# A change to a kernel

A Trainium2 kernel in raw Bass. Each change is traced through the code before it is run; then its result is given, and at the end why.

## The inputs

From the reference program:

~~~python
kernel_name = 'mk_vit_tower_d1_tok_img1024_r4_f1b3a9'
~~~

The reference program's inputs, by name, type and shape:

~~~text
x: float32 [32, 3, 96, 96]
L0_tok_W: float32 [256, 768]
L0_tok_b: float32 [256]
L0_tok_class_token: float32 [1, 1, 256]
L0_tok_pos_embedding: float32 [1, 37, 256]
L0_attn_ln1_w: float32 [256]
L0_attn_ln1_b: float32 [256]
L0_attn_q_w: float32 [256, 256]
L0_attn_q_b: float32 [256]
L0_attn_k_w: float32 [256, 256]
L0_attn_k_b: float32 [256]
L0_attn_v_w: float32 [256, 256]
L0_attn_v_b: float32 [256]
L0_attn_o_w: float32 [256, 256]
L0_attn_o_b: float32 [256]
L0_attn_ln2_w: float32 [256]
L0_attn_ln2_b: float32 [256]
L0_attn_fc_w: float32 [1024, 256]
L0_attn_fc_b: float32 [1024]
L0_attn_proj_w: float32 [256, 1024]
L0_attn_proj_b: float32 [256]
L0_ffn_gate_w: float32 [16, 256]
L0_ffn_Wg: float32 [16, 1024, 256]
L0_ffn_Wu: float32 [16, 1024, 256]
L0_ffn_Wd: float32 [16, 256, 1024]
L0_ffn_Sg: float32 [512, 256]
L0_ffn_Su: float32 [512, 256]
L0_ffn_Sd: float32 [256, 512]
~~~

## The kernel

This version passes the check below. Parts that the changes do not touch are left out, as marked.

~~~python
from contextlib import ExitStack
import numpy as np
import concourse.bass as bass
from concourse import mybir
P = 128
IMAGES, GRID, PATCH_K = 32, 36, 768
SEQ = GRID + 1
T = IMAGES * SEQ
TILES = -(-T // P)
TP = TILES * P
D = 256
KC = D // P
TKC = PATCH_K // P
H, HD = 16, 16
HH = H // 2
MLP = 1024
MC = MLP // P
E = 16
C = int(T * 2.0 / E)
HC = C // 2
HR = -(-HC // 16) * 16
SH = 512
SC = SH // P
ROW = D + E
BASE = SEQ + 2
BITS = 30
WAYS = 8
RBITS = 3
ROUNDS = BITS // RBITS
NOWHERE = 4096.0
PAIRS = MC // 2
WGU = 2 * KC * MLP
WEX = WGU + MC * D
# ... lines 34 to 37 left out
SPLIT = 256.0
XSPLIT = 64.0
PSPLIT = 16.0
SPLIT_TILES = range(2, 4)
HALVES = 8
# ... lines 43 to 48 left out
K_CHUNK = 2 * P
K_PART = K_CHUNK + TILES * E
# ... lines 51 to 54 left out
KCOLS = K_STEP + ROUNDS
F32 = mybir.dt.float32
BF16 = mybir.dt.bfloat16
F16 = mybir.dt.float16
# ... lines 59 to 63 left out
class Step:
    def __init__(self, i, c):
        self.i, self.c, self.par = i, c, c % 2
    @property
    def n(self):
        return self.i * 2 + self.c
    @property
    def half(self):
        return self.i + self.c // 2
    def off(self, k):
        return Step(self.i, self.c + k)
    def times(self, per, plus):
        return self.i * (2 * per) + (self.c * per + plus)
def vit_tower(nc, patches, sel, wtok, base, wqkv, bias, wo, wfc, wproj, cols, gate,
              wsh, wsd, wex, consts, out):
    with ExitStack() as ctx:
        def sb(name, shape, dt=F32):
            return ctx.enter_context(nc.sbuf_tensor(name, shape, dt))
        def sem(name):
            return ctx.enter_context(nc.semaphore(name))
        bank = [ctx.enter_context(nc.psum_tensor(f"bank{n}", [P, 512], F32)) for n in range(8)]
# ... lines 85 to 89 left out
        ps_logit, ps_count, ps_prefix, ps_slot = bank[0], bank[1], bank[0], bank[0][:, 320:320 + 4 * E]
        def ps_tok(t):
            return bank[7 if t % 2 and t < TILES - 1 else 0]
        def ps_shared(j):
            return bank[(3, 2)[j % 2]] if j < EARLY else bank[(3, 2, 5, 6)[j % 4]]
# ... lines 95 to 99 left out
        kst = sb("kst", [P, KCOLS])
# ... lines 101 to 115 left out
        wsh_s = sb("wsh_s", [P, KC, 2 * SH])
        wsd_s = sb("wsd_s", [P, SC, D])
        wex_s = [sb(f"wex_s{b}", [P, WEX]) for b in range(2)]
        patch_s = [sb(f"patch_s{b}", [P, TKC, P]) for b in range(2)]
        h_all = sb("h_all", [P, TILES, D])
        x_all = sb("x_all", [P, TILES, D])
# ... lines 122 to 147 left out
        yT = sb("yT", [P, KC, TP])
# ... lines 149 to 160 left out
        gef = sb("gef", [P, 2, TILES, E])
        pos = sb("pos", [P, TILES, E])
        pos2 = sb("pos2", [P, TILES, E])
        pos_b = sb("pos_b", [P, TILES, E], BF16)
        iota_b = sb("iota_b", [P, HC], BF16)
        cgt = sb("cgt", [P, E])
        late16, n_hot, n_dig = late[:].bitcast(BF16), TILES * 2 * HC, TILES * E * 4
        onehot = [late16[:, b * n_hot:(b + 1) * n_hot].rearrange("p (t e c) -> p t e c", e=2, c=HC) for b in range(2)]
        digits = late16[:, 2 * n_hot:2 * n_hot + n_dig].rearrange("p (t e k) -> p t e k", e=E, k=4)
# ... lines 170 to 180 stand in the diff
                     for i, t in enumerate(SPLIT_TILES)}
        taken1 = KC * 2 * SH
        def place1(n):
            nonlocal taken1
            taken1 += n
            assert taken1 <= WEX
            return wex_s[1][:, taken1 - n:taken1]
        wtok16 = [place1(ntok // 2).bitcast(F16).rearrange("p (k n) -> p k n", k=TKC) for _ in range(2)]
        patch16 = {}
        for i, t in enumerate(SPLIT_TILES):
            lo = nfc + (len(SPLIT_TILES) + i) * npatch
            patch16[t] = [wex_s[0][:, lo + b * npatch // 2:lo + (b + 1) * npatch // 2].bitcast(F16)
# ... lines 193 to 199 left out
        def w16(par, part, piece):
            if par == 0:
                return as16((wfc_s, wproj_s)[part])[:, piece * n16:(piece + 1) * n16]
            if part == 0:
                return as16(wsh_s)[:, piece * n16:(piece + 1) * n16]
            if piece < 6:
                return as16(wtok_s)[:, piece * n16:(piece + 1) * n16]
            return as16(wqkv_s)[:, (piece - 6) * n16:(piece - 5) * n16]
# ... lines 208 to 225 left out
        w_in = {n: sem(f"in_{n}") for n in ("bias", "consts", "tok", "qkv", "o", "proj", "moe")}
# ... lines 227 to 234 left out
        gu_in = [sem(f"gu_in{b}") for b in range(2)]
# ... lines 236 to 254 left out
        proj_done, hx_made, h2_made = sem("proj_done"), sem("hx_made"), sem("h2_made")
        f_stats, f_rstd, y_made = sem("f_stats"), sem("f_rstd"), sem("y_made")
        y_turned, yT_made = sem("y_turned"), sem("yT_made")
        v_passed, a_passed, p_passed = sem("v_passed"), sem("a_passed"), sem("p_passed")
# ... lines 259 to 262 left out
        cmp_made, counted = sem("cmp_made"), sem("counted")
        cut_turned = sem("cut_turned")
        split_made, prefixed = sem("split_made"), sem("prefixed")
# ... lines 266 to 271 stand in the diff
        xhi_made, xlo_made = sem("xhi_made"), sem("xlo_made")
        x_turned, xgT_made = sem("x_turned"), sem("xgT_made")
# ... lines 274 to 280 stand in the diff
        width = lambda lo: min(SPAN, T - lo)
        rows_of = lambda t: min(P, T - t * P)
# ... lines 283 to 295 stand in the diff
                sp.dma_start(patch_s[s.par][:], patches[s.n]).then_inc(late_in[s.par], 16)
            third = lambda c: slice(c * CHUNK, (c + 1) * CHUNK)
            half = TKC // 2
            marks = sel.bitcast(BF16)
            sp.dma_start(base_s[:], base).then_inc(w_in["tok"], 16)
            sp.dma_start(wtok_s[:, third(0), :], wtok[:, third(0), :]).then_inc(first_in[0], 16)
            sp.dma_start(patch_s[0][:, third(1), :], patches[0, :, third(1), :]).then_inc(first_in[1], 16)
            sp.dma_start(wtok_s[:, third(2), :], wtok[:, third(2), :]).then_inc(first_in[2], 16)
            sp.dma_start(sel16[:, 0:2 * P], marks[:, 0:2 * P]).then_inc(marks_in[0], 16)
            sp.wait_ge(base_made, 5)
            for q in range(1, 3):
                sp.dma_start(base16[q * BASE:(q + 1) * BASE, :], base_part[:, q, :]).then_inc(base_in, 16)
            sp.wait_ge(bias_made, 5)
            sp.dma_start(parts.rearrange("n (p j) -> p n j", p=P), bpart[:]).then_inc(bias_out, 16)
            sp.dma_start(patch_s[1][:, 0:half, :], patches[1, :, 0:half, :]).then_inc(patch_in[1], 16)
            sp.dma_start(raw_patch[2], patches[2]).then_inc(raw_in[2], 16)
            sp.wait_ge(ones_made, 2)
            sp.wait_ge(bias_out, 16)
            for n, q in enumerate(PARTS):
                sp.dma_start(bias_s[q:q + 1, :], parts[n:n + 1, :]).then_inc(bias_in, 16)
            for k in range(KC):
                sp.dma_start(wfc_raw[:, k * MLP:(k + 1) * MLP], wfc[:, k, :]).then_inc(fc_in[k], 16)
            sp.dma_start(sel16[:, 2 * P:TP], marks[:, 2 * P:TP]).then_inc(marks_in[1], 16)
            def load_gu(s, e):
                sp.dma_start(wex_s[s.par][:, 0:WGU], wex[e, :, 0:WGU]).then_inc(gu_in[s.par], 16)
            def load_dn(s, e):
                sp.dma_start(wex_s[s.par][:, WGU:WEX], wex[e, :, WGU:WEX]).then_inc(dn_in[s.par], 16)
            def store_y(s):
                sp.wait_ge(y_made, s.times(1, 1))
                sp.dma_start(rows[bass.ds(s.n * P, P), 0:D], y_s[s.par][:]).then_inc(y_out[s.par], 16)
            def next_patch(s):
                sp.wait_ge(tok_done, s.n - 1 if s.n >= 6 else 1 + s.par)
# ... lines 328 to 330 left out
            sp.dma_start(wo_s[:], wo).then_inc(w_in["o"], 16)
            sp.dma_start(wproj_s[:], wproj).then_inc(w_in["proj"], 16)
            for t in range(6, TILES):
# ... lines 334 to 348 stand in the diff
            load_dn(Step(0, 1), 1)
            for t in range(0, TILES, 2):
                sp.wait_ge(init_made, t + 2)
                sp.dma_start(out[t * P:(t + 2) * P, :].rearrange("(t p) d -> p t d", p=P), h_all[:, t:t + 2, :]).then_inc(init_out, 16)
            def next_gu(s):
                sp.wait_ge(wlo_made, s.times(HALVES, -HALVES))
                load_gu(s, s.n)
            def next_dn(s):
                sp.wait_ge(down_done, s.times(1, -1))
                load_dn(s, s.n)
            next_gu(Step(0, 2))
            with sp.Fori(0, E // 2 - 2) as i:
# ... lines 361 to 367 left out
        def _(gp):
# ... lines 369 to 373 left out
            for n, idx in enumerate(slot_g + slot_s):
                gp.iota(idx[:], [[0, 1]], base=T - HC + (n % 2) * (HR - HC), channel_multiplier=1).then_inc(spare_made, 1)
            def inverse_root(k, squares, base_count):
                gp.sem_inc(p_passed, 1)
                gp.tensor_scalar(tmp[:, k:k + 1], squares, 1 / D, EPS, ALU.mult, ALU.add).then_inc(p_chain, 1)
                gp.wait_ge(p_chain, base_count(1))
                return gp.tensor_tensor(rstd[:, k:k + 1], tmp[:, k:k + 1], nhalf[:], ALU.pow)
            def shift_of(k, t, at):
                gp.wait_ge(p_chain, at(2))
# ... lines 383 to 436 left out
            def gather(s, first):
# ... lines 438 to 441 left out
                for k in range(2):
                    b = 2 * s.par + k
                    gp.sem_inc(p_passed, 1)
                    gp.indirect_dma_start(xg[b][:], None, rows, bass.IndirectOffsetOnAxis(slot_g[b][:], 0))\
                      .then_inc(row_in[s.par], 16)
            def scatter(s, k):
# ... lines 448 to 451 left out
                gp.sem_inc(p_passed, 1)
                gp.indirect_dma_start(out, bass.IndirectOffsetOnAxis(slot_s[b][:], 0), eo[b], None,
                                      compute_op=ALU.add).then_inc(scattered, 16)
            def turn_rows(s, last):
                if not last:
                    gather(s.off(2), False)
                for k in range(2):
# ... lines 459 to 464 stand in the diff
            gather(Step(0, 0), True)
            gather(Step(0, 1), True)
# ... lines 467 to 476 left out
        def _(act):
# ... lines 478 to 481 left out
            act.dma_start(braw[:], bias).then_inc(w_in["bias"], 16)
# ... lines 483 to 486 left out
            act.dma_start(ident, consts[:, K_ID:K_TRI]).then_inc(w_in["consts"], 16)
            act.dma_start(colc[:], cols).then_inc(w_in["consts"], 16)
            act.wait_ge(base_made, 5)
            act.dma_start(patch_s[1][:, TKC // 2:, :], patches[1, :, TKC // 2:, :]).then_inc(first_in[3], 16)
            act.dma_start(wqkv_s[:], wqkv).then_inc(w_in["qkv"], 16)
# ... lines 492 to 495 left out
            def squares(k, t, src, done):
                nonlocal means
                means += 1
                act.sem_inc(a_passed, 1)
                act.activation(less[:, k, t:t + 1], total[:, k, t:t + 1], ACT.Copy, scale=-1 / D).then_inc(mean_made, 1)
# ... lines 501 to 504 left out
            def copy_h(s):
                act.wait_ge(tok_done, s.times(1, 1))
                act.activation(h_all[:, s.n, :], ps_tok(s.n)[:, 0:D], ACT.Copy,
                               scale=1 / (SPLIT * PSPLIT) if s.n in SPLIT_TILES else 1.0,
# ... lines 509 to 539 left out
            def affine(dst, src, col, w, b):
                for k in range(KC):
                    last = act.activation(dst[:, k, :], src[:, k * P:(k + 1) * P], ACT.Identity,
                                          scale=col[:, w + k:w + k + 1], bias=col[:, b + k:b + k + 1])
# ... lines 544 to 560 left out
            def turn_x2(s):
# ... lines 562 to 564 left out
                act.activation(x2_16[0][:], x2T[:], ACT.Copy).then_inc(x2hi_made, 1)
# ... lines 566 to 573 left out
            def turn_y(s):
                act.wait_ge(y_turned, s.times(1, 1))
                act.activation(yT[:, :, bass.ds(s.n * P, P)], ps_y.rearrange("p (k t) -> p k t", k=KC),
                               ACT.Copy).then_inc(yT_made, 1)
            def halve_tok():
                for c in range(3):
                    act.wait_ge(first_in[c], 16 if c == 2 else 32)
                    part = slice(c * CHUNK, (c + 1) * CHUNK)
                    act.activation(wtok16[0][:, part, :], wtok_s[:, part, :], ACT.Copy, scale=SPLIT).then_inc(tokhi_made, 1)
            halve_tok()
            act.wait_ge(w_in["consts"], 32)
            act.activation(col2[:], colc[:, COL_LN2W:COL_LN2W + 2 * KC], ACT.Copy, scale=XSPLIT).then_inc(col2_made, 1)
# ... lines 586 to 595 left out
            copy_h(Step(0, 2))
            turn_xn(Step(0, 1))
# ... lines 598 to 608 stand in the diff
                    turn_attn(s.off(-1))
                if t >= 2:
# ... lines 611 to 660 left out
            gelu_shared(0)
            squares_f(s9.off(-1))
# ... lines 663 to 693 stand in the diff
                               ACT.Copy, scale=SPLIT).then_inc(xgT_made, 1)
                act.activation(x16[s.par][0].rearrange("p k c -> p (k c)"), ps_xt[:, 0:KC * C],
                               ACT.Copy, scale=SPLIT).then_inc(xhi_made, 1)
            def gelu_e(s, p):
                act.wait_ge(egu_done, s.times(PAIRS, p + 1))
                act.activation(gel[p % 2], ps_gate[p % 2][:, 0:2 * C], ACT.Gelu,
                               scale=1 / SPLIT ** 2).then_inc(egel_made, 1)
            def copy_eoT(s):
                act.wait_ge(down_done, s.times(1, 1))
                for k in range(KC):
                    last = act.activation(eoT[:, k, :], ps_down[k][:, 0:C], ACT.Copy)
# ... lines 705 to 724 left out
        def _(ve):
            ve.wait_ge(w_in["tok"], 16)
            hi = base16[0:BASE]
            ve.tensor_copy(hi, base_s[:]).then_inc(base_made, 1)
            ve.wait_ge(base_made, 1)
            ve.tensor_tensor(base_rest, base_s[:], hi, ALU.subtract).then_inc(base_made, 1)
# ... lines 731 to 773 left out
            for k in range(KC):
# ... lines 775 to 778 left out
                ve.scalar_tensor_tensor(wfc16[1][:, part], wfc_raw[:, part], SPLIT, wfc16[0][:, part],
                                        ALU.mult, ALU.subtract).then_inc(fclo_made, 1)
            def cast_marks():
                ve.wait_ge(rest_in, 16)
                ve.tensor_copy(iota_b[:], kst[:, K_IOTA:K_IOTA + HC]).then_inc(v_passed, 1)
                ve.tensor_copy(same_b[:], kst[:, K_SAME:K_SAME + P]).then_inc(v_passed, 1)
                ve.tensor_copy(tri_b[:], kst[:, K_TRI:K_TRI + P]).then_inc(casts_made, 1)
            def heads(ap, g):
                return ap.rearrange("p (h d) -> p h d", d=HD)[:, g * HH:(g + 1) * HH]
            def qk_product(s, g, dst):
                q = heads(qk[s.par][:, 0:D], g).unsqueeze(2).to_broadcast([P, HH, H, HD])
                k = qk[s.par][:, D:2 * D].rearrange("p (j d) -> p j d", d=HD).unsqueeze(1).to_broadcast([P, HH, H, HD])
                ve.tensor_tensor(dst.rearrange("p (h j d) -> p h j d", h=HH, j=H), q, k, ALU.mult).then_inc(v_chain, 1)
            def qk_sum(s, g, src, at):
                ve.wait_ge(v_chain, at)
                ve.tensor_reduce(qkt[:, g * HH:(g + 1) * HH, :], src.rearrange("p (h j d) -> p h j d", h=HH, j=H),
                                 AX, ALU.add).then_inc(v_chain, 1)
            def normalise(s, at):
                ve.wait_ge(v_chain, at)
                ve.tensor_tensor(qkt[:], qkt[:], rden[:].unsqueeze(2).to_broadcast([P, H, H]), ALU.mult).then_inc(v_chain, 1)
            def v_product(s, g, dst, at):
                ve.wait_ge(v_made, s.times(1, 1))
                ve.wait_ge(v_chain, at)
                a = qkt[:, g * HH:(g + 1) * HH, :].rearrange("p h j -> p j h").unsqueeze(3).to_broadcast([P, H, HH, HD])
                v = vx[s.par][:].unsqueeze(2).to_broadcast([P, H, HH, HD])
                ve.tensor_tensor(dst.rearrange("p (j h e) -> p j h e", j=H, h=HH), a, v, ALU.mult).then_inc(prod_made, 1)
            def add_mlp(s):
                ve.wait_ge(proj_done, s.times(1, 1))
                ve.wait_ge(hx_made, s.times(1, 1))
                ve.scalar_tensor_tensor(h_all[:, s.n, :], ps_proj[:, 0:D], 1.0, hx[:], ALU.mult, ALU.add,
                                        accum_out=total[:, 2, s.n:s.n + 1]).then_inc(h2_made, 1)
            def combine(s):
                ve.wait_ge(exp_made, s.times(1, 1))
                ve.scalar_tensor_tensor(qk[s.par][:], ps_qk[:], 0.0, expo[:], ALU.max, ALU.add).then_inc(qk_made, 1)
            combine(Step(0, 0))
            def shared_hidden(j):
# ... lines 815 to 822 stand in the diff
                chain += n
                base = chain - n
                return lambda k: base + k
            def turn(t):
# ... lines 827 to 842 left out
                ve.tensor_reduce(den[:], qkt[:], AX, ALU.add).then_inc(v_chain, 1)
# ... lines 844 to 851 left out
                v_product(s, 1, late[:], scaled)
                if t + 1 < TILES:
# ... lines 854 to 867 stand in the diff
                chain += 1
                ins.then_inc(v_chain, 1)
                ve.wait_ge(v_chain, chain)
            lg = ps_logit[:, 0:TILES * E].rearrange("p (t e) -> p t e", e=E)
            ve.wait_ge(logits_done, 1)
            link(ve.tensor_reduce(mx[:], lg, AX, ALU.max))
            ve.tensor_tensor(score[:], lg, mx[:].unsqueeze(2).to_broadcast([P, TILES, E]), ALU.subtract).then_inc(centred, 1)
            ve.wait_ge(exps_made, 1)
            link(ve.tensor_reduce(sums[:], score[:], AX, ALU.add))
            link(ve.reciprocal(sums[:], sums[:]))
            for lo in range(0, TILES, 4):
                hi = min(lo + 4, TILES)
                by = [P, hi - lo, WAYS, E]
                ve.tensor_tensor(ways[:, lo:hi], score[:, lo:hi].unsqueeze(2).to_broadcast(by),
                                 sums[:, lo:hi].unsqueeze(2).unsqueeze(3).to_broadcast(by), ALU.mult).then_inc(ways_made, 1)
            ve.wait_ge(ways_made, len(ps_scoreT))
            lim = kst[:, K_LIM:K_LIM + TILES * E].rearrange("p (t e) -> p t e", e=E)
            ve.tensor_tensor(score[:], ways[:, :, 0, :], lim, ALU.min).then_inc(scores_made, 1)
# ... lines 886 to 897 stand in the diff
            def shared_out(t):
                ve.wait_ge(sd_done, (t | 1) + 1)
                n = rows_of(t)
                ve.tensor_tensor(h_all[0:n, t, :], ps_sd[t % 8][0:n], h_all[0:n, t, :], ALU.add).then_inc(init_made, 1)
            ve.wait_ge(scoreT_made, len(ps_scoreT))
            for r in range(ROUNDS):
                bit = BITS - RBITS * (r + 1)
                link(ve.tensor_scalar(judged, scoreT, thr.bitcast(F32), None, ALU.is_ge, ALU.add, accum_out=tally[:]))
                ve.tensor_scalar(enough[:], tally[:], C - 0.5, None, ALU.is_ge).then_inc(cmp_made, 1)
                if r:
                    link(ve.tensor_tensor(cand, cand, gain, ALU.bitwise_or))
# ... lines 909 to 916 stand in the diff
                if bit:
                    link(ve.tensor_tensor(thr, ahead, gain, ALU.bitwise_or))
            ve.tensor_tensor(cand, cand, gain, ALU.bitwise_or).then_inc(cmp_made, 1)
            ve.wait_ge(cut_turned, 1)
            link(ve.tensor_copy(cut[:], ps_count[:, P:P + E]))
# ... lines 922 to 927 stand in the diff
            link(ve.tensor_copy(cgt[:], ps_count[:, 0:E]))
# ... lines 929 to 982 stand in the diff
                                        1 / SPLIT ** 2, gel[p % 2], ALU.mult, ALU.mult).then_inc(ehid_made, 1)
            def take_weight(s):
                if not (isinstance(s.n, int) and s.n < 2):
                    ve.wait_ge(eo_made, s.times(2, -2))
                ve.wait_ge(row_in[s.par], s.half * 32 + 32)
                for k in range(2):
                    ve.tensor_copy(weight[2 * s.par + k][:], xg[2 * s.par + k][0:HC, bass.ds(s.n + D, 1)]).then_inc(weight_made, 1)
            def weigh(s):
                if not (isinstance(s.n, int) and s.n < 2):
                    ve.wait_ge(scattered, s.times(32, -32))
                for k in range(2):
                    ve.tensor_copy(slot_s[2 * s.par + k][0:HC], slot[:, s.n, k:k + 1])
                ve.wait_ge(e_turned, s.times(1, 1))
                ve.wait_ge(weight_made, s.times(2, 2))
                for k in range(2):
                    ve.tensor_scalar(eo[2 * s.par + k][0:HC], ps_ot[0:HC, k * D:(k + 1) * D],
                                     weight[2 * s.par + k][:], None, ALU.mult).then_inc(eo_made, 1)
# ... lines 1000 to 1006 stand in the diff
                    if p == 1 and not first:
                        weigh(s.off(-1))
                    if p == 2 and nxt:
                        split_x(s.off(1))
                    if nxt:
# ... lines 1012 to 1017 stand in the diff
                expert(Step(0, e), e == 0, False, E // 2 - FOUND_LATE + e)
            with ve.Fori(0, (E - 3 - FOUND_LATE) // 2) as i:
                expert(Step(i, FOUND_LATE), False, False)
                expert(Step(i, FOUND_LATE + 1), False, False)
# ... lines 1022 to 1026 left out
        def _(pe):
# ... lines 1028 to 1033 left out
            def embed(t):
# ... lines 1035 to 1044 left out
                if t in SPLIT_TILES:
                    pe.wait_ge(plo_made, t - 1)
                    products = [(patch16[t][b][:, k, :], wtok16[a][:, k, :]) for b, a in ((0, 0), (0, 1), (1, 0)) for k in range(TKC)]
                else:
                    if t >= 4:
                        pe.wait_ge(late_in[s.par], 16 * ((t - 2) // 2))
                    products = [(patch_s[s.par][:, k, :], wtok_s[:, k, :]) for k in range(TKC)]
# ... lines 1052 to 1097 left out
            def mlp(s):
                pe.wait_ge(x2hi_made, s.times(1, 1))
                products = [(k, 0, 0) for k in range(KC)] + [(k, 1, 0) for k in range(KC)] + [(k, 0, 1) for k in range(KC)]
# ... lines 1101 to 1109 left out
            def project_mlp(s):
# ... lines 1111 to 1117 left out
                last.then_inc(proj_done, 1)
# ... lines 1119 to 1130 left out
            def shared_gate_up(j):
                lo, m = SHARED[j]
                if j == 0:
# ... lines 1134 to 1147 stand in the diff
                for k in range(KC):
                    last = pe.matmul(ps_logit[:, t * E:(t + 1) * E], yT[:, k, t * P:(t + 1) * P], gate_s[:, k, :],
                                     start=(k == 0), stop=(k == KC - 1))
                return last
            def early(*blocks):
                for j in blocks:
                    for _ in shared_gate_up(j):
                        pass
            def keep_busy(n):
                for _ in range(n):
                    pe.matmul(ps_tr[:], ones_b[:], ones_b[:].unsqueeze(1).to_broadcast([P, 4, P]), start=True, stop=True)
# ... lines 1159 to 1162 left out
            pe.wait_ge(w_in["consts"], 32)
# ... lines 1164 to 1166 left out
            pe.wait_ge(w_in["qkv"], 16)
# ... lines 1168 to 1201 left out
            pe.wait_ge(w_in["o"], 16)
            turn(1, (7,), (8,))
            pe.wait_ge(fclo_made, 2)
            pe.wait_ge(w_in["proj"], 16)
            turn(2, (), (9,))
            turn(3)
            pe.wait_ge(w_in["moe"], 48)
# ... lines 1209 to 1224 left out
            pe.wait_ge(yT_made, TILES - 2)
            logits(TILES - 3)
            turn_y(s9.off(-1))
            pe.wait_ge(yT_made, TILES - 1)
            logits(TILES - 2)
            early(3)
            turn_y(s9)
            pe.wait_ge(yT_made, TILES)
# ... lines 1233 to 1239 stand in the diff
                    last = pe.matmul(ps_sd[t % 8][0:rows_of(t)], hshT[m][:, t * P:t * P + rows_of(t)], wsd_s[:, m, :],
                                     start=(m == 0), stop=(m == SC - 1))
                    if m == SC - 1:
                        last.then_inc(sd_done, 1)
                    yield
# ... lines 1245 to 1255 stand in the diff
                for t in range(4 * b, min(4 * b + 4, TILES)):
# ... lines 1257 to 1267 stand in the diff
            n = 2 * E
            g = ge[:].rearrange("p t k e -> p (t k e)")
            pe.matmul(ps_prefix[:, 0:TILES * n], tri_b[:], g, start=True, stop=False)
            for t in range(TILES - 1):
                left = TILES - 1 - t
                pe.matmul(ps_prefix[:, (t + 1) * n:TILES * n].rearrange("p (t c) -> p t c", c=n), ones_b[:],
                          g[:, t * n:(t + 1) * n].unsqueeze(1).to_broadcast([P, left, n]),
                          start=False, stop=(t == TILES - 2))
# ... lines 1276 to 1300 stand in the diff
                    for k in range(KC):
# ... lines 1302 to 1310 stand in the diff
                    pe.wait_ge(xlo_made, s.times(1, 1))
                if not (isinstance(s.n, int) and s.n == 0 and p < 2):
                    pe.wait_ge(ehid_made, s.times(PAIRS, p - 1))
                for w, dst in ((0, ps_gate), (KC, ps_up)):
                    for x in range(2):
                        m = 2 * p + x
                        products = [(k, a, b) for k in range(KC) for a, b in ((0, 0), (0, 1), (1, 0))]
                        for n, (k, a, b) in enumerate(products):
                            piece, lo = divmod((w + k) * MLP + m * P, n16)
                            last = pe.matmul(dst[p % 2][:, x * C:(x + 1) * C], w16(s.par, a, piece)[:, lo:lo + P],
                                             x16[s.par][b][:, k, :], start=(n == 0), stop=(n == len(products) - 1))
                last.then_inc(egu_done, 1)
            def down(s, p):
                if p == 0:
                    pe.wait_ge(dn_in[s.par], s.half * 16 + 16)
                pe.wait_ge(ehid_made, s.times(PAIRS, p + 1))
                for m in (2 * p, 2 * p + 1):
                    for k in range(KC):
                        lo = WGU + m * D + k * P
# ... lines 1330 to 1341 left out
            def expert(s, first, last, q=None):
                gate_up(s, 0)
                if first:
# ... lines 1345 to 1348 left out
                if not first:
                    turn_eo(s.off(-1))
                if q is not None:
                    pe.wait_ge(xhi_made, s.times(1, 1))
                    slots(q)
                down(s, 0)
# ... lines 1355 to 1368 stand in the diff
            expert(Step(0, E - 1), False, True)
            down(Step(0, E - 1), PAIRS - 1)
            turn_eo(Step(0, E - 1))
# ... lines 1372 to 1431 left out
~~~

## The check

Each version is built for the chip and then run in the instruction-level simulator with its race detector on. The run must end, and the outputs must be finite and agree with the reference within bounds. A version can fail by a data race, a semaphore race, a deadlock, NaN or inf, wrong values, a read of memory that it has not written, or a refusal by the build. The simulator fills memory that was never written with NaN and refuses most reads of bytes that still belong to an earlier tile.

## Change 1, to the kernel above

~~~diff
--- before.py
+++ after.py
@@ -170,11 +170,15 @@
         slotf = sb("slotf", [HC, E, 4])
         warm = sb("warm", [1, 2])
         slot = sb("slot", [HC, E, 2], U32)
-        gel_sh = sb("gel_sh", [P, 512])
+        gel_sh, up_sh = sb("gel_sh", [P, 512]), sb("up_sh", [P, 512])
         flat3 = lambda t: t[:].rearrange("p k n -> p (k n)")
         hshT = [flat3(wtok_s)[:, 0:TP], flat3(wqkv_s)[:, 0:TP], wex_s[1][:, WGU:WGU + TP], hsh_s[:]]
         as16 = lambda t: flat3(t).bitcast(F16)
         n16 = WGU // HALVES
+        nsh = KC * 2 * SH
+        wsh_raw = wex_s[1][:, 0:nsh]
+        wsh16 = [as16(wsh_s)[:, b * nsh:(b + 1) * nsh] for b in range(2)]
+        y16 = flat3(x_all).bitcast(F16).rearrange("p (s b k c) -> p s b k c", b=2, k=KC, c=2 * P)
         nfc = KC * MLP
         ntok, npatch = TKC * D, TKC * P
         raw_patch = {t: wex_s[0][:, nfc + i * npatch:nfc + (i + 1) * npatch].rearrange("p (k n) -> p k n", k=TKC)
@@ -266,6 +270,9 @@
         digits_made, hot_made, slots_done, slots_made = sem("digits_made"), sem("hot_made"), sem("slots_done"), sem("slots_made")
         sgu_done, sgel_made, shid_made = sem("sgu_done"), sem("sgel_made"), sem("shid_made")
         sd_done, init_made = sem("sd_done"), sem("init_made")
+        sup_made, phid_made, gef_made, part_made = sem("sup_made"), sem("phid_made"), sem("gef_made"), sem("part_made")
+        hot0_made, slot0_done, slot0_made = sem("hot0_made"), sem("slot0_done"), sem("slot0_made")
+        wsh_halved, y_halved = sem("wsh_halved"), sem("y_halved")
         slot_copied = sem("slot_copied")
         row_in = [sem(f"row_in{b}") for b in range(2)]
         whi_made, wlo_made = sem("whi_made"), sem("wlo_made")
@@ -274,7 +281,7 @@
         egu_done, egel_made, ehid_made = sem("egu_done"), sem("egel_made"), sem("ehid_made")
         down_done, eoT_made, e_turned, eo_made = sem("down_done"), sem("eoT_made"), sem("e_turned"), sem("eo_made")
         scattered, weight_made = sem("scattered"), sem("weight_made")
-        FOUND_LATE = 5
+        FOUND_LATE = 7
         BESIDE_PAIR = (range(0, 3), range(3, 6), range(6, 8), ())
         block = ctx.enter_context(nc.Block())
         SPAN = 2 * P
@@ -283,13 +290,10 @@
         SHARED = [(lo, m) for lo in range(0, TP, SPAN) for m in range(SC)]
         EARLY = 4
         REUSE = lambda j: 2 if j < EARLY + 2 else 4
-        STEPS = 4 * (len(SHARED) - EARLY)
-        BEFORE, TURNED = 4, 6
-        BESIDE = [6] * (ROUNDS - 1) + [0]
-        done_by = lambda r: BEFORE + TURNED + sum(BESIDE[:r])
-        HIDE = {r: [j for j in range(EARLY, len(SHARED)) if done_by(r - 1) < 4 * (j - EARLY + 1) <= done_by(r) or
-                    (r == 1 and 4 * (j - EARLY + 1) <= done_by(0))] if r else [] for r in range(ROUNDS)}
-        assert sum(len(h) for h in HIDE.values()) == len(SHARED) - EARLY
+        RAW = 2
+        BLOCK = 12
+        STEPS = BLOCK * (len(SHARED) - EARLY)
+        LATER = len(SHARED) - EARLY
         @block.sync
         def _(sp):
             def load_patch(s):
@@ -334,15 +338,17 @@
                 next_patch(Step(0, t))
             sp.dma_start(kst[:, K_TRI:KCOLS], consts[:, K_TRI:KCOLS]).then_inc(rest_in, 16)
             sp.dma_start(gate_s[:], gate).then_inc(w_in["moe"], 16)
-            sp.dma_start(wsh_s[:], wsh).then_inc(w_in["moe"], 16)
+            sp.dma_start(wsh_raw, wsh.rearrange("p k n -> p (k n)")).then_inc(w_in["moe"], 16)
             sp.dma_start(wsd_s[:], wsd).then_inc(w_in["moe"], 16)
             sp.wait_ge(fclo_made, 2)
             load_gu(Step(0, 0), 0)
             load_dn(Step(0, 0), 0)
             sp.wait_ge(tok_done, TILES)
-            load_gu(Step(0, 1), 1)
             for t in range(TILES):
                 store_y(Step(0, t))
+            sp.wait_ge(wsh_halved, 2)
+            sp.wait_ge(sgu_done, RAW)
+            load_gu(Step(0, 1), 1)
             sp.wait_ge(scores_made, 1)
             sp.dma_start(rows[:, D:ROW].rearrange("(t p) e -> p t e", p=P), score[:]).then_inc(score_out, 16)
             sp.wait_ge(sd_done, TILES)
@@ -459,6 +465,12 @@
                     scatter(s.off(-1), k)
             gp.wait_ge(num_done, 2 * TILES)
             gp.memset(eo_all, 0.0).then_inc(eo_cleared, 1)
+            for j in range(EARLY, len(SHARED)):
+                lo, m = SHARED[j]
+                n = width(lo)
+                gp.wait_ge(sup_made, j - EARLY + 1)
+                gp.tensor_tensor(hshT[m][:, lo:lo + n], up_sh[:, (j % 2) * SPAN:(j % 2) * SPAN + n],
+                                 gel_sh[:, (j % 2) * SPAN:(j % 2) * SPAN + n], ALU.mult).then_inc(phid_made, 1)
             for b in range(2):
                 gp.wait_ge(y_out[b], 16 * TILES // 2)
             gp.wait_ge(score_out, 16)
@@ -598,11 +610,19 @@
             copy_h(Step(0, 3))
             def gelu_shared(j):
                 act.wait_ge(sgu_done, j + 1)
-                if j >= 2:
+                if j >= EARLY + 2:
+                    act.wait_ge(phid_made, j - 1 - EARLY)
+                elif j >= 2:
                     act.wait_ge(shid_made, j - 1)
                 n = width(SHARED[j][0])
                 act.activation(gel_sh[:, (j % 2) * SPAN:(j % 2) * SPAN + n], ps_shared(j)[:, 0:n],
-                               ACT.Gelu).then_inc(sgel_made, 1)
+                               ACT.Gelu, scale=1.0 if j < RAW else 1 / (SPLIT * XSPLIT)).then_inc(sgel_made, 1)
+            def split_w(s, pieces):
+                for n in pieces:
+                    if n == 0:
+                        act.wait_ge(gu_in[s.par], s.half * 16 + 16)
+                        act.sem_inc(a_passed, 1)
+                    act.activation(w16(s.par, 0, n), wex_s[s.par][:, n * n16:(n + 1) * n16], ACT.Copy, scale=SPLIT).then_inc(whi_made, 1)
             def turn(t, soon=(), late_on=()):
                 s = Step(0, t)
                 if t >= 1:
@@ -663,31 +683,31 @@
             gelu(s9)
             gelu_shared(1)
             norm_f(s9.off(-1))
+            split_w(Step(0, 0), range(0, 3))
             squares_f(s9)
             gelu_shared(2)
             turn_y(s9.off(-1))
             norm_f(s9)
+            split_w(Step(0, 0), range(3, 6))
             turn_y(s9)
             gelu_shared(3)
             load_exp()
             act.wait_ge(centred, 1)
             act.activation(score[:], score[:], ACT.Exp).then_inc(exps_made, 1)
+            split_w(Step(0, 0), range(6, HALVES))
             for b in range(len(ps_scoreT)):
                 act.wait_ge(score_turned, b + 1)
                 lo = b * 512
                 n = min(512, T - lo)
                 act.activation(scoreT[:, lo:lo + n], ps_scoreT[b][:, 0:n], ACT.Copy).then_inc(scoreT_made, 1)
-            def split_w(s, pieces):
-                for n in pieces:
-                    if n == 0:
-                        act.wait_ge(gu_in[s.par], s.half * 16 + 16)
-                        act.sem_inc(a_passed, 1)
-                    act.activation(w16(s.par, 0, n), wex_s[s.par][:, n * n16:(n + 1) * n16], ACT.Copy, scale=SPLIT).then_inc(whi_made, 1)
-            act.wait_ge(proj_done, TILES)
             for j in range(EARLY, len(SHARED)):
                 gelu_shared(j)
-                if j - EARLY < HALVES:
-                    split_w(Step(0, 0), (j - EARLY,))
+                n = width(SHARED[j][0])
+                act.activation(up_sh[:, (j % 2) * SPAN:(j % 2) * SPAN + n], ps_shared(j)[:, SPAN:SPAN + n], ACT.Copy,
+                               scale=1 / (SPLIT * XSPLIT)).then_inc(sup_made, 1)
+            act.wait_ge(gef_made, 2)
+            for b in range(2):
+                act.activation(digits[:, :, :, 2 + b], gef[:, b], ACT.Copy, scale=kst[:, K_PART:K_PART + 1]).then_inc(part_made, 1)
             def turn_x(s):
                 act.wait_ge(x_turned, s.times(1, 1))
                 act.activation(xgT[s.par].rearrange("p k c -> p (k c)"), ps_xt[:, 0:KC * C],
@@ -815,8 +835,26 @@
                 lo, m = SHARED[j]
                 ve.wait_ge(sgel_made, j + 1)
                 n = width(lo)
-                ve.tensor_tensor(hshT[m][:, lo:lo + n], ps_shared(j)[:, SPAN:SPAN + n],
-                                 gel_sh[:, (j % 2) * SPAN:(j % 2) * SPAN + n], ALU.mult).then_inc(shid_made, 1)
+                ve.scalar_tensor_tensor(hshT[m][:, lo:lo + n], ps_shared(j)[:, SPAN:SPAN + n], 1.0 if j < RAW else 1 / (SPLIT * XSPLIT),
+                                        gel_sh[:, (j % 2) * SPAN:(j % 2) * SPAN + n], ALU.mult, ALU.mult).then_inc(shid_made, 1)
+            def halve_shared():
+                ve.wait_ge(w_in["moe"], 48)
+                ve.tensor_scalar(wsh16[0], wsh_raw, SPLIT, None, ALU.mult).then_inc(wsh_halved, 1)
+                ve.wait_ge(wsh_halved, 1)
+                ve.scalar_tensor_tensor(wsh16[1], wsh_raw, SPLIT, wsh16[0], ALU.mult, ALU.subtract).then_inc(wsh_halved, 1)
+            halved = 0
+            def halve_y(lo, hi):
+                nonlocal halved
+                ve.wait_ge(yT_made, 2 * hi)
+                ve.wait_ge(hx_made, 2 * hi)
+                y = yT[:, :, lo * SPAN:hi * SPAN].rearrange("p k (s c) -> p s k c", c=SPAN)
+                for s in range(lo, hi):
+                    halved += 1
+                    ve.tensor_scalar(y16[:, s, 0], y[:, s - lo], XSPLIT, None, ALU.mult).then_inc(y_halved, 1)
+                for s in range(lo, hi):
+                    ve.wait_ge(y_halved, halved)
+                    ve.scalar_tensor_tensor(y16[:, s, 1], y[:, s - lo], XSPLIT, y16[:, s, 0], ALU.mult, ALU.subtract).then_inc(y_halved, 1)
+                halved += hi - lo
             chain = 0
             def after(n):
                 nonlocal chain
@@ -854,14 +892,25 @@
                     combine(s.off(1))
             for t in range(TILES):
                 turn(t)
+            def split_w(s, pieces):
+                for n in pieces:
+                    ve.wait_ge(whi_made, s.times(HALVES, n + 1))
+                    ve.sem_inc(v_passed, 1)
+                    ve.scalar_tensor_tensor(w16(s.par, 1, n), wex_s[s.par][:, n * n16:(n + 1) * n16], SPLIT, w16(s.par, 0, n),
+                                            ALU.mult, ALU.subtract).then_inc(wlo_made, 1)
             s9 = Step(0, TILES - 1)
             add_mlp(s9.off(-2))
+            halve_shared()
+            halve_y(0, 3)
             cast_marks()
             add_mlp(s9.off(-1))
             shared_hidden(0)
+            halve_y(3, 4)
             shared_hidden(1)
             add_mlp(s9)
+            split_w(Step(0, 0), range(0, 3))
             shared_hidden(2)
+            split_w(Step(0, 0), range(3, 6))
             shared_hidden(3)
             def link(ins):
                 nonlocal chain
@@ -886,12 +935,7 @@
             step = kst[:, K_STEP:K_STEP + ROUNDS].bitcast(I32)
             ve.memset(cand, 0)
             link(ve.tensor_copy(thr, step[:, 0:1]))
-            def split_w(s, pieces):
-                for n in pieces:
-                    ve.wait_ge(whi_made, s.times(HALVES, n + 1))
-                    ve.sem_inc(v_passed, 1)
-                    ve.scalar_tensor_tensor(w16(s.par, 1, n), wex_s[s.par][:, n * n16:(n + 1) * n16], SPLIT, w16(s.par, 0, n),
-                                            ALU.mult, ALU.subtract).then_inc(wlo_made, 1)
+            halve_y(4, 5)
             def split_x(s):
                 ve.wait_ge(xhi_made, s.times(1, 1))
                 ve.tensor_tensor(x16[s.par][1], xgT[s.par], x16[s.par][0], ALU.subtract).then_inc(xlo_made, 1)
@@ -909,8 +953,6 @@
                 if bit:
                     chain += 1
                     ve.tensor_tensor(ahead, cand, step[:, r + 1:r + 2], ALU.bitwise_or).then_inc(v_chain, 1)
-                for j in HIDE[r]:
-                    shared_hidden(j)
                 ve.wait_ge(counted, r + 1)
                 with nc.allow_low_precision(reason="0 to 7 times a power of two: exact in float32, then cast to its integer"):
                     link(ve.tensor_scalar(gain, ps_count[:, 0:1], -1.0, float(1 << bit), ALU.add, ALU.mult))
@@ -922,6 +964,7 @@
             tb = cut[:].unsqueeze(1).to_broadcast([P, TILES, E])
             for k, op in enumerate((ALU.is_gt, ALU.is_equal)):
                 ve.tensor_tensor(ge[:, :, k, :], score[:], tb, op).then_inc(split_made, 1)
+            for k, op in enumerate((ALU.is_gt, ALU.is_equal)):
                 ve.tensor_tensor(gef[:, k, :, :], score[:], tb, op)
             ve.wait_ge(prefixed, 1)
             pf = ps_prefix[:, 0:TILES * 2 * E].rearrange("p (t k e) -> p t k e", k=2, e=E)
@@ -929,54 +972,61 @@
             link(ve.tensor_tensor(pos[:], pf[:, :, 1, :], cgt[:].unsqueeze(1).to_broadcast([P, TILES, E]), ALU.add))
             flat = lambda ap: ap.rearrange("p t e -> p (t e)")
             link(ve.scalar_tensor_tensor(flat(pos[:]), flat(pos[:]), -NOWHERE, flat(gef[:, 1]), ALU.add, ALU.mult))
-            link(ve.tensor_scalar(pos2[:], pf[:, :, 0, :], -NOWHERE, None, ALU.add))
-            link(ve.tensor_tensor(pos2[:], pos2[:], gef[:, 0], ALU.mult))
+            link(ve.scalar_tensor_tensor(pos2[:], pf[:, :, 0, :], -NOWHERE, gef[:, 0], ALU.add, ALU.mult))
             link(ve.scalar_tensor_tensor(flat(pos[:]), flat(pos[:]), NOWHERE, flat(pos2[:]), ALU.add, ALU.add))
-            link(ve.tensor_scalar(gef[:, 1], pos[:], float(HC) - 0.5, None, ALU.is_gt))
-            link(ve.tensor_scalar(gef[:, 0], pos[:], float(HC) - 0.5, None, ALU.is_lt))
-            for k, col in enumerate((K_CHUNK, K_PART)):
-                v = kst[:, col:col + TILES * E].rearrange("p (t e) -> p t e", e=E)
-                for b in range(2):
-                    last = ve.tensor_tensor(digits[:, :, :, 2 * k + b], gef[:, b], v, ALU.mult)
+            ve.tensor_scalar(gef[:, 1], pos[:], float(HC) - 0.5, None, ALU.is_gt).then_inc(gef_made, 1)
+            ve.tensor_scalar(gef[:, 0], pos[:], float(HC) - 0.5, None, ALU.is_lt).then_inc(gef_made, 1)
+            ve.wait_ge(gef_made, 2)
+            link(ve.scalar_tensor_tensor(flat(pos_b[:]), flat(gef[:, 1]), -float(HC), flat(pos[:]), ALU.mult, ALU.add))
+            chunk = kst[:, K_CHUNK:K_CHUNK + TILES * E].rearrange("p (t e) -> p t e", e=E)
+            for b in range(2):
+                last = ve.tensor_tensor(digits[:, :, :, b], gef[:, b], chunk, ALU.mult)
             last.then_inc(digits_made, 1)
-            link(ve.scalar_tensor_tensor(flat(pos_b[:]), flat(gef[:, 1]), -float(HC), flat(pos[:]), ALU.mult, ALU.add))
             iota = iota_b[:].unsqueeze(1).unsqueeze(1).to_broadcast([P, TILES, 2, HC])
             def hot(q):
-                if q >= 2:
-                    ve.wait_ge(slots_done, q - 1)
+                if q == 2:
+                    ve.wait_ge(slot0_done, 2)
+                elif q > 2:
+                    ve.wait_ge(slots_done, q - 2)
                 a = pos_b[:, :, 2 * q:2 * q + 2].unsqueeze(3).to_broadcast([P, TILES, 2, HC])
                 ve.tensor_tensor(onehot[q % 2], a, iota, ALU.is_equal).then_inc(hot_made, 1)
+            def hot0(e):
+                a = pos_b[:, :, e:e + 1].to_broadcast([P, TILES, HC])
+                ve.tensor_tensor(onehot[0][:, :, e, :], a, iota_b[:].unsqueeze(1).to_broadcast([P, TILES, HC]),
+                                 ALU.is_equal).then_inc(hot0_made, 1)
+            def token0(e):
+                ve.wait_ge(slot0_done, e + 1)
+                f = slotf[:, e, :]
+                ve.tensor_copy(f, ps_slot[0:HC, 4 * e:4 * e + 4]).then_inc(slot0_made, 1)
+                ve.wait_ge(slot0_made, e + 1)
+                link(ve.scalar_tensor_tensor(slot[:, e, :], f[:, 0:2], float(P), f[:, 2:4], ALU.mult, ALU.add))
             def tokens(q):
-                ve.wait_ge(slots_done, q + 1)
+                ve.wait_ge(slots_done, q)
                 f = slotf[:, 2 * q:2 * q + 2, :]
                 ve.tensor_copy(f.rearrange("p e k -> p (e k)"), ps_slot[0:HC, 8 * q:8 * q + 8]).then_inc(slots_made, 1)
-                ve.wait_ge(slots_made, q + 1)
+                ve.wait_ge(slots_made, q)
                 link(ve.scalar_tensor_tensor(slot[:, 2 * q:2 * q + 2, :], f[:, :, 0:2], float(P), f[:, :, 2:4], ALU.mult, ALU.add))
             def copy_slot(s):
                 for k in range(2):
                     ve.tensor_copy(slot_g[2 * s.par + k][0:HC], slot[:, s.n, k:k + 1]).then_inc(slot_copied, 1)
-            hot(0)
-            hot(1)
-            tokens(0)
+            hot0(0)
+            split_w(Step(0, 0), (6,))
+            token0(0)
             ve.wait_ge(spare_made, 8)
             ve.wait_ge(eo_cleared, 1)
             copy_slot(Step(0, 0))
-            copy_slot(Step(0, 1))
+            hot0(1)
             shared_out(0)
             shared_out(1)
-            hot(2)
-            split_w(Step(0, 0), range(0, 3))
-            tokens(1)
-            for t in range(2, 6):
+            token0(1)
+            copy_slot(Step(0, 1))
+            split_w(Step(0, 0), (7,))
+            for t in range(2, 8):
                 shared_out(t)
-            split_w(Step(0, 0), range(3, HALVES))
-            tokens(2)
-            shared_out(6)
-            shared_out(7)
+            hot(1)
             split_x(Step(0, 0))
             shared_out(8)
             shared_out(9)
-            hot(E // 2 - FOUND_LATE)
             def hidden(s, p):
                 ve.wait_ge(egel_made, s.times(PAIRS, p + 1))
                 ve.scalar_tensor_tensor(hexT[:, 2 * p:2 * p + 2, :].rearrange("p m c -> p (m c)"), ps_up[p % 2][:, 0:2 * C],
@@ -1000,7 +1050,7 @@
             def expert(s, first, last, q=None):
                 nxt = not isinstance(s.n, int) or s.n < E - 1
                 take_weight(s)
-                if not last:
+                if not last and not first:
                     copy_slot(s.off(2))
                 for p in range(PAIRS):
                     hidden(s, p)
@@ -1012,6 +1062,8 @@
                         split_w(s.off(1), BESIDE_PAIR[p])
                     if p == 0 and q is not None:
                         tokens(q)
+                        if first:
+                            copy_slot(s.off(2))
                     if p == PAIRS - 1 and q is not None and q < E // 2 - 1:
                         hot(q + 1)
             for e in range(FOUND_LATE):
@@ -1134,14 +1186,23 @@
                     pe.wait_ge(v_made, TILES)
                 if j == 1:
                     pe.wait_ge(qk_made, TILES)
-                if j >= REUSE(j):
+                if j >= EARLY + 4:
+                    pe.wait_ge(sup_made, j - 4 - EARLY + 1)
+                elif j >= REUSE(j):
                     pe.wait_ge(shid_made, j - REUSE(j) + 1)
+                if j < RAW:
+                    products = [(wsh_raw, yT[:, k, lo:lo + width(lo)], k) for k in range(KC)]
+                else:
+                    if j == RAW:
+                        pe.wait_ge(wsh_halved, 2)
+                    pe.wait_ge(y_halved, 6 if lo < 3 * SPAN else 2 * (lo // SPAN + 1))
+                    products = [(wsh16[a], y16[:, lo // SPAN, b, k, 0:width(lo)], k) for a, b in ((0, 0), (1, 0), (0, 1)) for k in range(KC)]
                 for x in range(2):
-                    for k in range(KC):
-                        last = pe.matmul(ps_shared(j)[:, x * SPAN:x * SPAN + width(lo)],
-                                         wsh_s[:, k, x * SH + m * P:x * SH + (m + 1) * P], yT[:, k, lo:lo + width(lo)],
-                                         start=(k == 0), stop=(k == KC - 1))
-                        if x == 1 and k == KC - 1:
+                    for n, (w, y, k) in enumerate(products):
+                        at = k * 2 * SH + x * SH + m * P
+                        last = pe.matmul(ps_shared(j)[:, x * SPAN:x * SPAN + width(lo)], w[:, at:at + P], y,
+                                         start=(n == 0), stop=(n == len(products) - 1))
+                        if x == 1 and n == len(products) - 1:
                             last.then_inc(sgu_done, 1)
                         yield
             def logits(t):
@@ -1233,7 +1294,11 @@
             logits(TILES - 1).then_inc(logits_done, 1)
             def shared_down(t):
                 if t == 0:
-                    pe.wait_ge(shid_made, len(SHARED))
+                    pe.wait_ge(shid_made, EARLY)
+                elif t % 2 == 0:
+                    pe.wait_ge(phid_made, min(4 * (t // 2 + 1), len(SHARED)) - EARLY)
+                if t == 4:
+                    pe.wait_ge(phid_made, LATER)
                 if t >= 8:
                     pe.wait_ge(init_made, 2)
                 for m in range(SC):
@@ -1245,11 +1310,12 @@
             def chain_of(parts):
                 for part in parts:
                     yield from part
-            filler = chain_of([shared_gate_up(j) for j in range(EARLY, len(SHARED))] + [shared_down(t) for t in range(TILES)])
-            def fill(n):
+            blocks = chain_of([shared_gate_up(j) for j in range(EARLY, len(SHARED))])
+            downs = chain_of([shared_down(t) for t in range(TILES)])
+            def fill(filler, n):
                 for _ in range(n):
-                    next(filler, None)
-            fill(BEFORE)
+                    next(filler)
+            fill(blocks, BLOCK)
             pe.wait_ge(casts_made, 1)
             for b in range(len(ps_scoreT)):
                 pe.wait_ge(ways_made, b + 1)
@@ -1257,11 +1323,14 @@
                     n = t % 4 * P
                     last = pe.transpose(ps_scoreT[b][:, n:n + P], ways[:, t].rearrange("p k e -> p (k e)"), ident)
                 last.then_inc(score_turned, 1)
-            fill(TURNED)
+            fill(blocks, 2 * BLOCK)
             for r in range(ROUNDS):
                 pe.wait_ge(cmp_made, r + 1)
                 pe.matmul(ps_count[:, 0:1], same_b[:], enough[:], start=True, stop=True).then_inc(counted, 1)
-                fill(BESIDE[r])
+                if r < 2:
+                    fill(downs, 4)
+                else:
+                    fill(blocks, 17 if r < ROUNDS - 1 else 13)
             pe.wait_ge(cmp_made, ROUNDS + 1)
             pe.transpose(ps_count[:, P:P + E], cand[0:E].bitcast(F32).to_broadcast([E, P]), ident[0:E, 0:E]).then_inc(cut_turned, 1)
             pe.wait_ge(split_made, 2)
@@ -1276,25 +1345,31 @@
             for t in range(TILES):
                 last = pe.matmul(ps_count[:, 0:E], ones_b[:], ge[:, t, 0, :], start=(t == 0), stop=(t == TILES - 1))
             last.then_inc(prefixed, 1)
+            def slots0(e):
+                pe.wait_ge(hot0_made, e + 1)
+                if e:
+                    pe.wait_ge(slot0_made, e)
+                for t in range(TILES):
+                    last = pe.matmul(ps_slot[0:HC, 4 * e:4 * e + 4], onehot[0][:, t, e, :], digits[:, t, e, :],
+                                     start=(t == 0), stop=(t == TILES - 1))
+                last.then_inc(slot0_done, 1)
             def slots(q):
-                pe.wait_ge(hot_made, q + 1)
-                if q:
-                    pe.wait_ge(slots_made, q)
+                pe.wait_ge(hot_made, q)
+                pe.wait_ge(slot0_made, 2)
+                if q >= 2:
+                    pe.wait_ge(slots_made, q - 1)
                 for e in (2 * q, 2 * q + 1):
                     for t in range(TILES):
                         last = pe.matmul(ps_slot[0:HC, 4 * e:4 * e + 4], onehot[q % 2][:, t, e % 2, :], digits[:, t, e, :],
                                          start=(t == 0), stop=(t == TILES - 1))
                 last.then_inc(slots_done, 1)
-            left = STEPS + 4 * TILES - done_by(ROUNDS)
-            assert left >= 20
-            fill(left - 20)
+            fill(downs, 8)
             pe.wait_ge(digits_made, 1)
-            slots(0)
-            fill(4)
-            slots(1)
-            fill(4)
-            slots(2)
-            fill(8)
+            pe.wait_ge(part_made, 2)
+            slots0(0)
+            fill(downs, 3)
+            slots0(1)
+            fill(downs, 9)
             def turn_x(s):
                 pe.wait_ge(row_in[s.par], s.half * 32 + 32)
                 for b in range(2):
@@ -1302,9 +1377,9 @@
                         last = pe.transpose(ps_xt[:, k * C + b * HC:k * C + (b + 1) * HC],
                                             xg[2 * s.par + b][0:HC, k * P:(k + 1) * P], ident[0:HC, 0:HC])
                 last.then_inc(x_turned, 1)
-            pe.wait_ge(slots_made, E // 2 - FOUND_LATE)
+            pe.wait_ge(slot0_made, 2)
             turn_x(Step(0, 0))
-            fill(4)
+            fill(downs, 4 * TILES - 28)
             def gate_up(s, p):
                 if p == 0:
                     pe.wait_ge(wlo_made, s.times(HALVES, HALVES))
@@ -1355,14 +1430,14 @@
                 gate_up(s, 2)
                 if not last:
                     if q is not None:
-                        pe.wait_ge(slots_made, q + 1)
+                        pe.wait_ge(slots_made, q)
                     turn_x(s.off(1))
                 down(s, 1)
                 gate_up(s, 3)
                 down(s, 2)
             for e in range(FOUND_LATE):
                 expert(Step(0, e), e == 0, False, E // 2 - FOUND_LATE + e)
-            pe.wait_ge(slots_made, E // 2)
+            pe.wait_ge(slots_made, E // 2 - 1)
             with pe.Fori(0, (E - 1 - FOUND_LATE) // 2) as i:
                 expert(Step(i, FOUND_LATE), False, False)
                 expert(Step(i, FOUND_LATE + 1), False, False)
~~~

### Trace

**Step 1. Hunks in order.**
- Adds `up_sh`, `wsh_raw` (columns 0:2048 of `wex_s[1]`), `wsh16` (over `wsh_s`) and `y16` (over `x_all`).
- Adds ten semaphores. `FOUND_LATE` goes from 5 to 7.
- Drops the `HIDE` tables. `RAW = 2`, `BLOCK = 12`, `STEPS` and `LATER` come in.
- Sync queue: `wsh` lands in `wsh_raw`, and `load_gu(Step(0, 1), 1)` moves later behind two waits.
- GpSimd: a loop over j = 4..19 multiplies `up_sh` by `gel_sh` into `hshT`, incrementing `phid_made`.
- ScalarE: `gelu_shared` gets new waits and a scale, `split_w` moves earlier, the later blocks copy up into `up_sh`, and two digit planes move here (`part_made`). `act.wait_ge(proj_done, TILES)` goes.
- VectorE: `halve_shared`, `halve_y`, an earlier `split_w`, no hidden blocks in the rounds, and `hot0`/`token0` for experts 0 and 1.
- TensorE: three-product shared blocks, new waits, and `filler` split into `blocks` and `downs` with new fill counts. `slots0` comes in and the slot waits are renumbered.

**Step 2. Sizes.** T = 32·37 = 1184, TILES = 10, TP = 1280, KC = 2, SC = 4, C = 148, HC = 74, WGU = 4096, WEX = 6144. `SHARED` has 5·4 = 20 blocks, so `LATER` = 16. ROUNDS = 30 // 3 = 10. The old tables agree: 4 + 6 + 9·6 = 64 = 4·16.

**Step 3. Does `wsh_raw` collide in `wex_s[1]`?** It takes 0:2048, `taken1 = KC * 2 * SH` starts the other pieces at 2048, and `hshT[2]` starts at 4096. `load_gu(Step(0, 1), 1)` overwrites 0:4096 only after `wait_ge(wsh_halved, 2)` and `wait_ge(sgu_done, RAW)`. Those cover both halvings and the raw reads of blocks 0 and 1. `tok_done` at TILES covers `wtok16`.

**Step 4. Are `y16` bytes produced before use?** Per span, 2·2·256 float16 elements fill 512 float32 columns, two tiles of `x_all`. `halve_y(0, 3)` gives 6 increments, `(3, 4)` brings 8 and `(4, 5)` brings 10. The waits are 6 for lo < 768, then 8 at 768 and 10 at 1024. The counts match. `hx_made` at 2·hi is the guard on `x_all`; the body that makes `hx` is left out.

**Step 5. Does early `split_w` overwrite live weights?** `w16(0, 0, n)` is `wfc_s`. The first ScalarE pieces follow `gelu(s9)`, whose body is left out, so its wait cannot be quoted. The low parts go to `wproj_s` on VectorE after `add_mlp(s9)`, which has `ve.wait_ge(proj_done, s.times(1, 1))`, here 10. The low half is closed.

**Step 6. `gel_sh`, `up_sh` and bank reuse.** At j = 6 the gelu waits `phid_made` ≥ 1, block 4's product; at j = 19 it waits 14, block 17's. j = 4 and 5 wait `shid_made` 3 and 4. For PSUM, block 8 waits `sup_made` ≥ 1 and block 19 waits 12, block 15's copy, the previous user of that bank. The gelu reader runs before the up copy on ScalarE, whose queue the Trainium skill's PSUM page calls strict FIFO. The GpSimd operands `hshT`, `up_sh` and `gel_sh` are all SBUF, as the same page requires of that engine.

**Step 7. How many steps does one block yield?** For j ≥ 2, `products` runs over three (a, b) pairs and KC = 2 values of k, so 6 entries. `for x in range(2)` doubles that, and `yield` sits in the inner loop: 12 steps, with `last.then_inc(sgu_done, 1)` on the twelfth. Sixteen later blocks need 192 steps, which is what `STEPS` evaluates to, though no printed line now uses it.

**Step 8. How many steps are drawn from `blocks`?** `fill(blocks, BLOCK)` draws 12. `fill(blocks, 2 * BLOCK)` brings 36, blocks 4, 5 and 6. In rounds 0 and 1 the branch is `fill(downs, 4)`, so nothing is drawn. Rounds 2 to 8 draw 17 each, 7·17 = 119, total 155. Round 9 draws 13, total 168. 168 / 12 = 14, so blocks 4 to 17 are issued and blocks 18 and 19 are not.

**Step 9. Does anything else issue the missing 24 steps?** After the rounds every printed call is on `downs`: 8 in rounds 0 and 1, then 8, 3, 9 and `4 * TILES - 28` = 12, total 40 = 4·TILES. That generator is consumed exactly. `early` is called before `blocks` exists. The region from `def shared_down` to `def gate_up` is printed in full between kernel and hunks. The left-out lines in `expert` cannot help on time, since the blocks of step 10 come before it. Nor does `next(filler)` complain: it raises only on overrun, and this is an underrun.

**Step 10. Who waits for blocks 18 and 19?** `sgu_done` stops at 4 + 14 = 18. ScalarE runs `for j in range(EARLY, len(SHARED))`. At j = 17 it waits 18 and passes. At j = 18, `act.wait_ge(sgu_done, j + 1)` asks for 19 and never passes. The digit copies that increment `part_made` come after this loop on that queue, so `part_made` stays 0.

TensorE runs `fill(downs, 8)`. Tiles 2 and 3 want `phid_made` ≥ 8 − 4 = 4, which is reached. It then stops at `pe.wait_ge(part_made, 2)`. Even beyond that, tile 4 wants `phid_made` ≥ `LATER` = 16, while GpSimd can reach only 14, stuck at `gp.wait_ge(sup_made, j - EARLY + 1)` = 15. VectorE stops at `token0(0)` on `slot0_done`. Sync holds at `sd_done` TILES.

**Step 11. Can an earlier fault pre-empt it?** Rounds 0 and 1 now run tiles 0 and 1 of `downs`, after `shid_made` ≥ 4, reading `hshT` columns 0:256, all from blocks 0 to 3. The banks of `ps_sd` are left out, so whether those writes meet live shared blocks cannot be read. `gef` is rewritten in place between `link`s that wait on `v_chain`; `gef_made` 2 orders the ScalarE reads. No printed line shows a race.

**Step 12. Slot renumbering.** `slots(q)` starts at q = E // 2 − 7 = 1, waits `hot_made` ≥ 1 and `slot0_made` ≥ 2, and increments `slots_done`. `tokens(1)` waits for 1. `hot(2)` reuses `onehot[0]` after `slot0_done` 2. This scheme is consistent, though never reached past the block in step 10.

**Step 13. Weighing.** The missing 24 steps are certain on every schedule, since the counts are fixed in Python. The doubts in steps 4, 5 and 11 are only possibilities resting on hidden lines. The forecast is that TensorE, ScalarE, GpSimd, VectorE and the sync queue will end up waiting for shared blocks 18 and 19, which no instruction computes: a deadlock.

Verdict before the run: it deadlocks (chance of passing: 4 in 100).

### Result

The version deadlocked.

~~~text
DeadlockException: Deadlock detected!
simulate(): machine quiescent with 9 timeline(s) still parked — deadlock:
  The program has branches, so an instruction said to be still to come may never run.
  Core 0: ACT is stuck at I-1532 (EventSemaphore, just before kernel.py:618): sgu_done (Sem207) is 18 and must be >= 19. Everything found on this core that adds to it has run; PE I-4644 (Matmult, kernel.py:1203) is the last in program order.
  Core 0: DVE is stuck at I-2187 (TensorCopy, kernel.py:1000): slot0_done (Sem217) is 0 and must be >= 1. PE I-4689 (Matmult, kernel.py:1353) would add 1, but comes 10 instructions after I-4679, where PE is stuck; 1 more instruction would add to it.
  Core 0: PL is stuck at I-592 (TensorTensor, kernel.py:472): sup_made (Sem212) is 14 and must be >= 15. ACT I-1534 (Activation, kernel.py:706) would add 1, but comes 2 instructions after I-1532, where ACT is stuck; 1 more instruction would add to it.
  Core 0: SP is stuck at I-120 (DMACopy, kernel.py:326): sd_done (Sem210) is 4 and must be >= 10. PE I-4707 (Matmult, kernel.py:1305) would add 1, but comes 26 instructions after I-4679, where PE is stuck; 5 more instructions would add to it.
  Core 0: PE is stuck at I-4679 (EventSemaphore, just before kernel.py:1353): part_made (Sem215) is 0 and must be >= 2. ACT I-1540 (Activation, kernel.py:710) would add 1, but comes 
~~~

## Trying a fix

Steps 8 to 10 found it: ACT's `sgu_done` at 18, needing 19, is block 18, never issued; PE's `part_made`, PL's `sup_made` and SP's `sd_done` follow. The PE line is cut. Supplying 24 steps in rounds 2 to 9 keeps the early bank order.

~~~diff
--- before.py
+++ after.py
@@ -1331,5 +1331,5 @@
                     fill(downs, 4)
                 else:
-                    fill(blocks, 17 if r < ROUNDS - 1 else 13)
+                    fill(blocks, 20 if r < ROUNDS - 1 else 16)
             pe.wait_ge(cmp_made, ROUNDS + 1)
             pe.transpose(ps_count[:, P:P + E], cand[0:E].bitcast(F32).to_broadcast([E, P]), ident[0:E, 0:E]).then_inc(cut_turned, 1)
~~~

The draws become 12 + 24 + 7·20 + 16 = 192, exactly `STEPS`, so `next(filler)` neither overruns nor leaves a block behind. `sgu_done` can reach 20 and `phid_made` 16, which releases the digit copies and tile 4. Blocks 18 and 19 wait only for `y_halved` 10 and for `sup_made` 11 and 12, all reachable. The remaining risk is the code behind the old stop: renumbered slots, later tiles and hidden bank placements, none yet run. Those printed waits are consistent. Chance of passing: 85 in 100.

The patched version passed the check.

The run confirms that the 24 added draws clear the deadlock and that the later tiles and renumbered slots run through; the patched version was not run on a chip. The patch cures the fault: the missing matmuls now exist, no wait is loosened, and no part of the change is given up. Drawing the same steps after the rounds, before `pe.wait_ge(cmp_made, ROUNDS + 1)`, would also emit the missing matmuls, but this was not run.

## Why change 1 failed

The rule comes from the code: each step must be drawn, since an undrawn step of a generator emits no instruction. The earlier kernel computed its remainder, `left = STEPS + 4 * TILES - done_by(ROUNDS)`, where the change wrote literal counts.

A chip would hang too (not run): the matmuls that should raise the semaphore are absent from the program, and the debugging page of the Trainium skill lists unsatisfiable waits as a cause of hangs.

The trace in hindsight. The forecast was right. Steps 7 to 10 decided it, and the semaphore values match the message.

Step 1 is false in "Adds ten semaphores": the hunk adds nine (`sup_made`, `phid_made`, `gef_made`, `part_made`, `hot0_made`, `slot0_done`, `slot0_made`, `wsh_halved`, `y_halved`). It is also loose in saying that `STEPS` comes in: the kernel already had `STEPS = 4 * (len(SHARED) - EARLY)`, and the hunk only replaces the 4 by `BLOCK`. Neither slip touches the finding.

Steps 4, 5 and 11 left doubts on left-out lines: the body that makes `hx`, the wait in `gelu`, the banks of `ps_sd`. The patched version changes none of those lines, keeps tiles 0 and 1 of `downs` in rounds 0 and 1, and passes, so the simulator finds no fault there; for the chip this stays open. Step 12's numbering also ran through in the patched version.

To carry over. When a change lengthens a generator's items or replaces a computed remainder by literal draw counts, add up every draw and compare it with the items the other engines wait for, because `next(filler)` reports only overrun.
